# A change to a kernel

A Trainium2 kernel in Tile. Each change is traced through the code before it is run; then its result is given, and at the end why.

## The inputs

From the reference program:

~~~python
kernel_name = 'mk_gnn_preln_d2_gnn_r8_15b216'
~~~

The reference program's inputs, by name, type and shape:

~~~text
x: float32 [12500, 128]
src: int32 [400000]
dst: int32 [400000]
edge_attr_64: float32 [400000, 64]
edge_type_8: int32 [400000]
edge_weight1: float32 [400000, 1]
L0_gnn_We1: float32 [320, 32]
L0_gnn_be1: float32 [32]
L0_gnn_We2: float32 [32, 128]
L0_gnn_be2: float32 [128]
L0_gnn_Wn1: float32 [256, 64]
L0_gnn_bn1: float32 [64]
L0_gnn_Wn2: float32 [64, 128]
L0_gnn_bn2: float32 [128]
L1_gnn_W: float32 [8, 128, 128]
L1_gnn_b: float32 [8, 128]
~~~

## The kernel

This version passes the check below. Parts that the changes do not touch are left out, as marked.

~~~python
from contextlib import ExitStack
import concourse.bass as bass
import concourse.tile as tile
from concourse import mybir
from concourse.bass import ds
from concourse._compat import with_exitstack
F32 = mybir.dt.float32
F32R = mybir.dt.float32r
BF16 = mybir.dt.bfloat16
I32 = mybir.dt.int32
AF = mybir.ActivationFunctionType
OP = mybir.AluOpType
AX = mybir.AxisListType
ENG = mybir.EngineType
PSUM = bass.MemoryType.PSUM
DRAM = bass.MemoryType.DRAM
P = 128
D = 128
DE = 64
R = 8
N = 12500
E = 400000
EPS = 1e-5
NJ = -(-N // P)
NP = P * NJ
GJ = 7
CT = 8
CE = CT * P
SC = 3
ST = SC * CT
NT = -(-E // P)
NC = -(-E // CE)
NS = -(-NC // SC)
NSP = NS + NS % 2
NCP = NSP * SC
NTP = NCP * CT
CR = next(i for i in range(P, 0, -1) if NCP % i == 0)
CQ = NCP // CR
WB = 42
WR = 3 * WB
T0 = 12 * CT
NONE = 16384
LAG = 60
DONE = "done"
LEAST = [(N * s * SC * CE) // E - LAG for s in range(NS)]
@with_exitstack
def gnn_kernel(
    ctx: ExitStack,
    tc: tile.TileContext,
    x: bass.AP,
    src: bass.AP,
    dst_t: bass.AP,
    et: bass.AP,
    ew: bass.AP,
    dst_c: bass.AP,
# ... lines 56 to 61 left out
    wn1: bass.AP,
    bn1: bass.AP,
    wn2: bass.AP,
    bn2: bass.AP,
    w: bass.AP,
    b: bass.AP,
    eye: bass.AP,
    iota: bass.AP,
    nodes: bass.AP,
    least: bass.AP,
    out: bass.AP,
):
    nc = tc.nc
    block = nc.cur_bb
    queues = {}
    def traced():
        return len(block.bb.instructions)
    def in_order(start, *engines):
        for i in block.bb.instructions[start:]:
            if i.engine in engines:
                if i.engine in queues:
                    tc.add_manual_dep(
                        i, queues[i.engine].name,
                        mybir.DependencyInfo(mybir.DependencyClass.NoSync,
                                             mybir.DependencyReason.DATA), reason="in order")
                queues[i.engine] = i
    start = traced()
    const = ctx.enter_context(tc.tile_pool(name="const", bufs=1))
    dram = ctx.enter_context(tc.tile_pool(name="dram", bufs=1, space=DRAM))
    tab_a = dram.tile([NP, 32], F32, name="tab_a")
    tab_cb = dram.tile([NP * 3, 96], BF16, name="tab_cb")
    agg0_d = dram.tile([NP + P, D], F32, name="agg0_d")
    x1_d = dram.tile([NP + P, D], F32, name="x1_d")
    agg_d = dram.tile([NP + P, D], F32, name="agg_d")
    tab_h = dram.tile([NP + P, R * D], F32, name="tab_h")
    rel_d = dram.tile([NCP, CE], BF16, name="rel_d")
    ends_d = dram.tile([2, NCP], F32, name="ends_d")
    span_d = dram.tile([1, NSP], F32, name="span_d")
    ident = const.tile([P, P], F32, name="ident")
    w_node = const.tile([P, P], F32, name="w_node")
    eps_t = const.tile([P, 1], F32, name="eps_t")
    nc.vector.memset(eps_t, EPS)
    src0 = const.tile([P, T0], I32, name="src0")
    src_sb = const.tile([P, NTP], I32, name="src_sb")
    iota_f = const.tile([P, P], F32, name="iota_f")
    nid = const.tile([WR, 1], F32, name="nid")
    nid_b = const.tile([WR, CE], BF16, name="nid_b")
    w_ea = const.tile([P, 64], F32, name="w_ea")
    w_e2 = const.tile([P, 4, D], F32, name="w_e2")
    w_msg = const.tile([P, 64], F32, name="w_msg")
    w_n2 = const.tile([P, 2 * D], F32, name="w_n2")
    b_e1 = const.tile([P, 1], F32, name="b_e1")
    b_e2 = const.tile([P, 1], F32, name="b_e2")
    b_n1 = const.tile([P, 1], F32, name="b_n1")
    b_n2 = const.tile([P, D], F32, name="b_n2")
    w_f = const.tile([P, R * D], F32, name="w_f")
    b_f = const.tile([P, R * D], F32, name="b_f")
    ew_sb = const.tile([P, NTP], F32, name="ew_sb")
    hidx_sb = const.tile([P, NTP], I32, name="hidx_sb")
    rel_t = const.tile([P, NTP], F32, name="rel_t")
    rel_s = const.tile([P, NTP], F32, name="rel_s")
    cidx = const.tile([1, NCP], I32, name="cidx")
    span = const.tile([1, NSP], I32, name="span")
    reach = const.tile([1, NSP], I32, name="reach")
    bad = const.tile([1, 1], I32, name="bad")
    base = const.tile([P, NSP], F32, name="base")
    gpool = ctx.enter_context(tc.tile_pool(name="gather", bufs=1))
# ... lines 129 to 131 left out
    groups, g = [], 0
    while g < NJ:
        n = min(GJ if g else 4, NJ - g)
        groups.append((g, n))
        g += n
    def zero(zeros, table):
        rows = table.rearrange("(p j) d -> p j d", p=P)
        for g in range(0, NJ + 1, 4):
            n = min(4, NJ + 1 - g)
            nc.sync.dma_start(rows[:, g:g + n, :], zeros[:, :n, :])
            yield
    kept = tc.tile_pool(name="n0k", bufs=1)
    keep = kept.__enter__()
    with tc.tile_pool(name="n0", bufs=2) as pool, \
            tc.tile_pool(name="n0_ps", bufs=4, space=PSUM) as psum:
        warm = pool.tile([P, 1], F32, name="warm")
        nc.scalar.activation(warm, eps_t, AF.Sqrt)
        xs = []
        for i, (g, n) in enumerate(groups):
            xg = pool.tile([P, GJ, D], F32, name="xg", bufs=7)
# ... lines 152 to 159 left out
        acbs, xms, quads = [], [], []
        DVE_CENTRES = (0, len(groups) - 2, len(groups) - 1)
        def products():
            i, q, m, hT = quads.pop(0)
            (acb, rs), (g, n) = acbs[i], groups[i]
            pn = psum.tile([P, 4, P], F32, name="pn")
# ... lines 166 to 171 left out
            if q + m == n:
                at = pool.tile([P, GJ, 32], F32, name="at")
# ... lines 174 to 176 left out
        def turned(i):
            n = groups[i][1]
            for q in range(0, n, 4):
                m = min(4, n - q)
                pt = psum.tile([P, 4, P], F32, name="pt")
                for j in range(m):
                    nc.tensor.transpose(pt[:, j, :], xms[i][:, q + j, :], ident)
                hT = pool.tile([P, 4, P], F32, name="hT", bufs=4)
                nc.scalar.activation(hT[:, :m, :], pt[:, :m, :], AF.Relu)
                quads.append((i, q, m, hT))
                if len(quads) > 2:
                    products()
        for i, (xg, (g, n)) in enumerate(zip(xs, groups)):
            if i % 4 == 0:
                g0 = g
                st = pool.tile([P, 4 * GJ, 6], F32, name="st")
                rs = keep.tile([P, 4 * GJ], F32, name=f"rs{g}")
# ... lines 194 to 196 left out
            mean = pool.tile([P, GJ], F32, name="mean", bufs=4)
            nc.vector.tensor_add(mean[:, :n], st[:, k:k + n, 1], st[:, k:k + n, 4])
            nc.vector.tensor_scalar(mean[:, :n], mean[:, :n], 0.5, None, op0=OP.mult)
            xm = pool.tile([P, GJ, D], F32, name="xm", bufs=6)
# ... lines 201 to 203 left out
            if i % 4 == 3 or i == len(groups) - 1:
                m = k + n
                dm = pool.tile([P, 4 * GJ], F32, name="dm")
                nc.vector.tensor_sub(dm[:, :m], st[:, :m, 1], st[:, :m, 4])
                var = pool.tile([P, 4 * GJ], F32, name="var")
                nc.vector.tensor_add(var[:, :m], st[:, :m, 2], st[:, :m, 5])
                sq = pool.tile([P, 4 * GJ], F32, name="sq")
# ... lines 211 to 213 left out
                sd = pool.tile([P, 4 * GJ], F32, name="sd")
                nc.scalar.activation(sd[:, :m], var[:, :m], AF.Sqrt, bias=eps_t, scale=1.0 / D)
                nc.vector.reciprocal(rs[:, :m], sd[:, :m])
            acb = keep.tile([P, n, P], F32, name=f"acb{g}")
# ... lines 218 to 225 left out
    with tc.tile_pool(name="n1", bufs=2) as pool:
# ... lines 227 to 243 left out
        rows = pool.tile([CR, CQ, CE], I32, name="rows", bufs=1)
        nc.sync.dma_start(rows, dst_c.rearrange("(s c) e -> s c e", c=CQ))
        lo = pool.tile([CR, CQ], F32, name="lo", bufs=1)
        hi = pool.tile([CR, CQ], F32, name="hi", bufs=1)
        nc.vector.tensor_reduce(lo, rows, AX.X, OP.min)
        nc.sync.dma_start(ends_d[0:1, :].rearrange("o (s c) -> (o s) c", c=CQ), lo)
        rel = pool.tile([CR, CQ, CE], BF16, name="rel", bufs=1)
        nc.vector.tensor_sub(rel, rows, lo[:, :, None].to_broadcast([CR, CQ, CE]))
        nc.sync.dma_start(rel_d.rearrange("(s c) e -> s c e", c=CQ), rel)
        nc.vector.scalar_tensor_tensor(rows, rows, float(N), rows, op0=OP.is_lt, op1=OP.mult)
        nc.vector.tensor_reduce(hi, rows, AX.X, OP.max)
        nc.sync.dma_start(ends_d[1:2, :].rearrange("o (s c) -> (o s) c", c=CQ), hi)
        for (acb, rs), (g, n) in zip(acbs, groups):
            cb = pool.tile([P, GJ, 96], F32, name="cb")
            nc.vector.tensor_tensor(cb[:, :n, :], acb[:, :, 32:128],
                                    rs[:, :, None].to_broadcast([P, n, 96]), op=OP.mult)
            cs = pool.tile([P, GJ, 3, 96], BF16, name="cs")
            nc.scalar.copy(cs[:, :n, 0, :], cb[:, :n, :])
            nc.vector.tensor_sub(cb[:, :n, :], cb[:, :n, :], cs[:, :n, 0, :])
            nc.scalar.copy(cs[:, :n, 1, :], cb[:, :n, :])
            nc.vector.tensor_sub(cs[:, :n, 2, :], cb[:, :n, :], cs[:, :n, 1, :])
            nc.sync.dma_start(cb_g[:, g:g + n, :],
                              cs[:, :n, :, :].rearrange("p j q d -> p j (q d)"))
        los = pool.tile([1, NCP], F32, name="los", bufs=1)
        his = pool.tile([1, NCP], F32, name="his", bufs=1)
        nc.sync.dma_start(los, ends_d[0:1, :])
        nc.sync.dma_start(his, ends_d[1:2, :])
        slo = pool.tile([1, NSP], F32, name="slo", bufs=1)
        shi = pool.tile([1, NSP], F32, name="shi", bufs=1)
        nc.vector.tensor_scalar(cidx, los, 3.0, None, op0=OP.mult)
        nc.vector.tensor_reduce(slo, los.rearrange("o (s c) -> o s c", c=SC), AX.X, OP.min)
        nc.vector.tensor_reduce(shi, his.rearrange("o (s c) -> o s c", c=SC), AX.X, OP.max)
        nc.vector.tensor_copy(span, slo)
        nc.sync.dma_start(span_d, slo)
        nc.sync.dma_start(base, span_d.to_broadcast([P, NSP]))
        nc.sync.dma_start(rel_s.bitcast(I32), dst_s)
        nc.vector.tensor_sub(rel_s.rearrange("p (s t) -> p s t", t=ST),
                             rel_s.bitcast(I32).rearrange("p (s t) -> p s t", t=ST),
                             base[:, :, None].to_broadcast([P, NSP, ST]))
        nc.sync.dma_start(src_sb, src)
        zeros = pool.tile([P, 4, D], F32, name="zeros", bufs=1)
        nc.vector.memset(zeros, 0.0)
        for _ in zero(zeros, agg0_d):
            pass
        v1 = pool.tile([1, NCP], F32, name="v1", bufs=1)
        vs = pool.tile([1, 3], F32, name="vs", bufs=1)
        nc.vector.scalar_tensor_tensor(v1, his, 1.0 - WB, los, op0=OP.add, op1=OP.subtract)
        nc.vector.tensor_reduce(vs[:, 0:1], v1[:, :NC], AX.X, OP.max)
        v2 = pool.tile([1, NSP], F32, name="v2", bufs=1)
        nc.vector.tensor_sub(v2, shi, slo)
        nc.vector.tensor_scalar(reach, v2, 1.0, None, op0=OP.add)
        nc.vector.tensor_scalar(v2, v2, 1.0 - P, None, op0=OP.add)
        nc.vector.tensor_reduce(vs[:, 1:2], v2[:, :NS], AX.X, OP.max)
        v3 = pool.tile([1, NS], F32, name="v3", bufs=1)
        nc.sync.dma_start(v3, least)
        nc.vector.tensor_sub(v3, v3, slo[:, :NS])
        nc.vector.tensor_reduce(vs[:, 2:3], v3, AX.X, OP.max)
        vm = pool.tile([1, 1], F32, name="vm", bufs=1)
        nc.vector.tensor_reduce(vm, vs, AX.X, OP.max)
        nc.vector.tensor_scalar(bad, vm, 0.0, None, op0=OP.is_gt)
    kept.__exit__(None, None, None)
    in_order(start, ENG.SP)
    def gather_a(idx):
        gb = gpool.tile([P, CT, 32], F32, name="gb", bufs=16)
        for t in range(CT):
            nc.gpsimd.indirect_dma_start(
                out=gb[:, t, :], out_offset=None, in_=tab_a,
                in_offset=bass.IndirectOffsetOnAxis(ap=idx(t), axis=0))
        return gb
    class Edges:
        def __init__(self, pool, psum):
            self.pool, self.psum = pool, psum
        def load(self, c, row):
            self.eat = self.pool.tile([P, 512], F32, name="eat", bufs=5)
            nc.sync.dma_start(self.eat, ea[ds(c, 1), :, :].rearrange("o k e -> (o k) e"))
            self.win = self.pool.tile([WR, 96], BF16, name="win", bufs=8)
            nc.sync.dma_start(self.win, tab_cb[ds(row, WR), :])
        def load_rel(self, c):
            self.relb = self.pool.tile([WR, CE], BF16, name="relb", bufs=4)
            nc.sync.dma_start(self.relb, rel_d[c:c + 1, :].to_broadcast([WR, CE]))
        def ends_T(self):
            self.ohT = self.pool.tile([WR, CE], BF16, name="ohT", bufs=4)
            nc.vector.tensor_tensor(self.ohT, self.relb, nid_b, op=OP.is_equal)
        def ends_T_of(self, c, node):
            dstb = self.pool.tile([WR, CE], I32, name="dstb")
            nc.sync.dma_start(dstb, dst_c[ds(c, 1), :].to_broadcast([WR, CE]))
            self.ohT = self.pool.tile([WR, CE], BF16, name="ohT", bufs=4)
            nc.vector.tensor_scalar(self.ohT, dstb, node, None, op0=OP.is_equal)
        def first(self, gb):
            agT = self.pool.tile([P, 256], F32, name="agT", bufs=2)
            nc.vector.transpose(agT, gb.rearrange("p t f -> p (t f)"))
            pre = self.psum.tile([P, 256], F32, name="pre")
            for i in range(2):
                nc.tensor.matmul(pre[64 * i:64 * i + 64, :], w_ea,
                                 self.eat[:, 256 * i:256 * i + 256], start=True, stop=False)
            for a in range(4):
                nc.tensor.matmul(pre[32 * a:32 * a + 32, :], self.win[:, 64:96],
                                 self.ohT[:, 256 * a:256 * a + 256], start=False, stop=True)
            z = self.pool.tile([P, 256], F32, name="z", bufs=2)
            nc.vector.tensor_add(z, pre, agT)
            self.h1 = self.pool.tile([P, 256], F32, name="h1", bufs=2)
            nc.scalar.activation(self.h1, z, AF.Relu, bias=b_e1)
        def second(self):
            self.em = []
            for h in range(2):
                pm = self.psum.tile([P, 512], F32, name=f"pm{h}")
                for i in range(2):
                    a = 2 * h + i
                    nc.tensor.matmul(pm[:, 256 * i:256 * i + 256], w_e2[:, a, :], self.h1,
                                     start=True, stop=True)
                em = self.pool.tile([P, 512], F32, name=f"em{h}", bufs=2)
                nc.scalar.activation(em, pm, AF.Relu, bias=b_e2)
                self.em.append(em)
        def third(self):
            u = self.psum.tile([P, 512], F32, name="u")
            for h in range(2):
                nc.tensor.matmul(u[64 * h:64 * h + 64, :], self.win[:, 0:64],
                                 self.ohT[:, 512 * h:512 * h + 512], start=True, stop=False)
            for h in range(2):
                nc.tensor.matmul(u[64 * h:64 * h + 64, :], w_msg, self.em[h],
                                 start=False, stop=True)
            self.h2 = self.pool.tile([P, 512], F32, name="h2", bufs=2)
            nc.scalar.activation(self.h2, u, AF.Relu, bias=b_n1)
        def fourth(self):
            self.nm = self.pool.tile([P, CT, 2, D], F32R, name="nm", bufs=2)
            vs = []
            for k in range(2):
                pq = self.psum.tile([P, 4, D], F32, name=f"pq{k}")
                for i in range(2):
                    nc.tensor.matmul(pq[:, 2 * i:2 * i + 2, :],
                                     self.h2[:, P * (2 * k + i):P * (2 * k + i) + P], w_n2,
                                     start=True, stop=True)
                v = self.pool.tile([P, 4, D], F32, name="v", bufs=2)
                nc.vector.tensor_add(v, pq, b_n2[:, None, :].to_broadcast([P, 4, D]))
                nc.scalar.activation(self.nm[:, 4 * k:4 * k + 4, 0, :], v, AF.Relu)
                vs.append(v)
            for k, v in enumerate(vs):
                nm = self.nm[:, 4 * k:4 * k + 4, :, :]
                nc.vector.scalar_tensor_tensor(nm[:, :, 1, :], v, 0.0, nm[:, :, 0, :],
                                               op0=OP.max, op1=OP.subtract)
        def ends(self, rel):
            self.oh = self.pool.tile([P, CT, P], F32R, name="oh", bufs=2)
            nc.vector.tensor_tensor(self.oh, iota_f[:, None, :].to_broadcast([P, CT, P]),
                                    rel[:, :, None].to_broadcast([P, CT, P]), op=OP.is_equal)
        def fifth(self, acc, start, stop):
            for i in range(CT):
                nc.tensor.matmul(acc, self.oh[:, i, :],
                                 self.nm[:, i, :, :].rearrange("p q d -> p (q d)"),
                                 start=(start and i == 0), stop=(stop and i == CT - 1))
    def window0(pool, row, n):
        aw = pool.tile([P, D], F32, name="aw0", bufs=2)
        nc.sync.dma_start(aw[:n, :], agg0_d[ds(row, n), :])
        return aw
    def add0(pool, aw, acc, n):
        a2 = pool.tile([P, D], F32, name="a20", bufs=2)
        nc.vector.tensor_add(a2[:n, :], aw[:n, :], acc[:n, 0:D])
        nc.vector.tensor_add(a2[:n, :], a2[:n, :], acc[:n, D:2 * D])
        return a2
    def deviation(pool, xt):
        st = pool.tile([P, 6], F32, name="st1", bufs=3)
        nc.vector.bn_stats(st, xt)
        mv = pool.tile([P, 2], F32, name="mv1", bufs=3)
        nc.vector.bn_aggr(mv, st)
        sd = pool.tile([P, 1], F32, name="sd1", bufs=3)
        nc.scalar.activation(sd, mv[:, 1:2], AF.Sqrt, bias=eps_t)
        return mv, sd
    def normed(pool, xt, mv, sd):
        rs = pool.tile([P, 1], F32, name="rs1", bufs=3)
        nc.vector.reciprocal(rs, sd)
        t = pool.tile([P, D], F32, name="t1", bufs=3)
        nc.vector.tensor_scalar(t, xt, mv[:, 0:1], rs, op0=OP.subtract, op1=OP.mult)
        return t
    def plus_normed(pool, xt, mv, sd):
        x0 = pool.tile([P, D], F32, name="x0", bufs=3)
        nc.vector.scalar_tensor_tensor(x0, normed(pool, xt, mv, sd), 0.0, xt,
                                       op0=OP.max, op1=OP.add)
        return x0
    def rows_h(pool, psum, row, x0, aw, banks):
        x1 = pool.tile([P, D], F32, name="x1", bufs=3)
        nc.vector.tensor_add(x1, x0, aw)
        nc.sync.dma_start(x1_d[ds(row, P), :], x1)
        nc.sync.dma_start(out[ds(row, P), :], x1)
        mv, sd = deviation(pool, x1)
        yield
        t = normed(pool, x1, mv, sd)
        yield
        pt = psum.tile([P, 512], F32, name=banks[0])
        nc.tensor.transpose(pt[:, 0:P], t, ident)
        hT = pool.tile([P, P], F32, name="hT1", bufs=3)
        nc.scalar.activation(hT, pt[:, 0:P], AF.Relu)
        ht = pool.tile([P, R * D], F32, name="ht1", bufs=3)
        phs = [None, None]
        for k in range(3):
            yield
            if k:
                cols = slice(512 * (k - 1), 512 * k)
                nc.vector.tensor_add(ht[:, cols], phs[k - 1], b_f[:, cols])
                nc.sync.dma_start(tab_h[ds(row, P), cols], ht[:, cols])
            if k < 2:
                phs[k] = psum.tile([P, 512], F32, name=banks[1 + k])
                nc.tensor.matmul(phs[k], hT, w_f[:, 512 * k:512 * k + 512], start=True, stop=True)
    def table_h(pool, psum, row, banks=("ph", "ph", "ph")):
        xt = pool.tile([P, D], F32, name="xt", bufs=3)
        nc.sync.dma_start(xt, x[ds(row, P), :])
        aw = pool.tile([P, D], F32, name="aw1")
        nc.sync.dma_start(aw, agg0_d[ds(row, P), :])
        yield
        mv, sd = deviation(pool, xt)
        yield
        x0 = plus_normed(pool, xt, mv, sd)
        yield from rows_h(pool, psum, row, x0, aw, banks)
    with tc.tile_pool(name="e0", bufs=2) as pool, \
            tc.tile_pool(name="e0_ps", bufs=1, space=PSUM) as psum:
        start = traced()
        chunks, accs, work = {}, {}, []
        waiting = []
        active = []
        begun = 0
        def tables(upto):
            first = begun + len(waiting)
            waiting.extend(range(first, upto))
        def start_one(banks=("ph", "ph", "ph")):
            nonlocal begun
            active.append([table_h(pool, psum, waiting.pop(0) * P, banks), 0])
            begun += 1
            go_on(active[-1])
        def go_on(one):
            one[1] += 1
            if next(one[0], DONE) is DONE:
                active.remove(one)
        def node_steps():
            for one in list(active):
                go_on(one)
            if waiting and (not active or active[-1][1] > (3 if len(waiting) > 1 else 4)):
                start_one()
        def load(c):
            e = Edges(pool, psum)
            row = nc.values_load(cidx[0:1, c:c + 1], engines=[ENG.SP], min_val=0,
                                 max_val=3 * (N - 1),
                                 skip_runtime_bounds_check_because="a chunk's least dst is a node")
            e.load_rel(c)
            e.load(c, nc.s_assert_within(
                row, 0, 3 * (NP - WB), skip_runtime_bounds_check_because="WB < NP - N"))
            chunks[c] = e
        def prepare():
            zeros = pool.tile([P, 4, D], F32, name="zeros", bufs=1)
            nc.vector.memset(zeros, 0.0)
            nc.sync.dma_start(w_f.rearrange("i (r o) -> i r o", r=R), w.rearrange("r i o -> i r o"))
            nc.sync.dma_start(b_f, b.to_broadcast([P, R * D]))
            yield
            nc.sync.dma_start(hidx_sb, et)
            yield
            nc.sync.dma_start(rel_t.bitcast(I32), dst_t)
            yield
            nc.sync.dma_start(ew_sb, ew)
            nc.vector.scalar_tensor_tensor(hidx_sb, src_sb, float(R), hidx_sb,
                                           op0=OP.mult, op1=OP.add)
            yield
            nc.vector.tensor_sub(rel_t.rearrange("p (s t) -> p s t", t=ST),
                                 rel_t.bitcast(I32).rearrange("p (s t) -> p s t", t=ST),
                                 base[:, :, None].to_broadcast([P, NSP, ST]))
            nc.sync.dma_start(x1_d[NP:NP + P, :], zeros[:, 0, :])
            yield from zero(zeros, agg_d)
        def sum_up(c):
            s, k = divmod(c, SC)
            if k == 0:
                row = nc.values_load(
                    span[0:1, s:s + 1], engines=[ENG.SP], min_val=0, max_val=N - 1,
                    skip_runtime_bounds_check_because="a span's least dst is a node")
                x0 = None
                if s == NS - 1:
                    xt = pool.tile([P, D], F32, name="xt", bufs=3)
                    nc.sync.dma_start(xt, x[ds(row, P), :])
                    x0 = plus_normed(pool, xt, *deviation(pool, xt))
                accs[s] = row, window0(pool, row, P), x0, psum.tile([P, 2 * D], F32, name="acc")
            row, aw, x0, acc = accs[s]
            stop = k == SC - 1 or c == NC - 1
            chunks.pop(c).fifth(acc, k == 0, stop)
            if not stop:
                return
            a2 = add0(pool, aw, acc, P)
            if s < NS - 1:
                nc.sync.dma_start(agg0_d[ds(row, P), :], a2)
                tables(NJ if s == NS - 2 else max(0, LEAST[s + 1] // P))
            else:
                active.insert(0, [rows_h(pool, psum, row, x0, a2, ("pre", "pq0", "pq1")), 0])
                while active:
                    for one in list(active):
                        go_on(one)
        def fourth(c):
            chunks[c].fourth()
        def ends_T(c):
            if c < NC:
                chunks[c].ends_T()
        prepared = prepare()
        AHEAD = 3
        for i in range(-AHEAD, NC + 1):
            if 0 <= i + AHEAD < NC:
                load(i + AHEAD)
            if i < 0:
                continue
            new, old = i < NC, 0 < i
            if i == 0:
                ends_T(0)
            if i == NC - 1:
                fourth(i - 1)
                sum_up(i - 1)
                old = False
                while active or len(waiting) > 2:
                    if not active:
                        start_one()
                    go_on(active[0])
                spare = [("ph", "pm0", "pm1"), ("u", "ph", "u")]
                while waiting:
                    start_one(spare.pop(0))
            if new:
                gb = gather_a(lambda t: (src0 if i * CT < T0 else src_sb)[
                    :, i * CT + t:i * CT + t + 1])
                chunks[i].first(gb)
            if old:
                fourth(i - 1)
            if new:
                chunks[i].second()
                ends_T(i + 1)
                chunks[i].ends(rel_s[:, i * CT:(i + 1) * CT])
            if i == NC - 1:
                for one in active:
                    while one[1] < 4:
                        go_on(one)
            if old:
                sum_up(i - 1)
            if new:
                chunks[i].third()
            if i < NC - 1:
                node_steps()
            if i > 4:
                next(prepared, None)
        in_order(start, ENG.SP, ENG.DVE, ENG.Activation, ENG.PE)
    tab_hr = tab_h[0:NP, :].rearrange("n (r o) -> (n r) o", r=R)
    def gather_h(pool, idx):
        hg = pool.tile([P, D], F32, name="hg", bufs=24)
        nc.gpsimd.indirect_dma_start(
            out=hg, out_offset=None, in_=tab_hr,
            in_offset=bass.IndirectOffsetOnAxis(ap=idx, axis=0))
        return hg
    def sums(pool, iota_p, acc, hg, rel, ew_t, start, stop):
        oh = pool.tile([P, P], F32, name="oh1", bufs=4)
        nc.vector.tensor_scalar(oh, iota_p, rel, ew_t, op0=OP.is_equal, op1=OP.mult)
        nc.tensor.matmul(acc, oh, hg, start=start, stop=stop)
    def add_out(pool, acc, row):
        aw = pool.tile([P, D], F32, name="aw")
        nc.sync.dma_start(aw, agg_d[ds(row, P), :])
        xw = pool.tile([P, D], F32, name="xw1")
        nc.sync.dma_start(xw, x1_d[ds(row, P), :])
        a2 = pool.tile([P, D], F32, name="a2")
        nc.vector.tensor_add(a2, aw, acc)
        nc.sync.dma_start(agg_d[ds(row, P), :], a2)
        o = pool.tile([P, D], F32, name="o")
        nc.vector.scalar_tensor_tensor(o, a2, 0.0, xw, op0=OP.max, op1=OP.add)
        nc.sync.dma_start(out[ds(row, P), :], o)
    with tc.tile_pool(name="e1", bufs=2) as pool, \
            tc.tile_pool(name="e1_io", bufs=1, space=PSUM) as iop, \
            tc.tile_pool(name="e1_acc", bufs=2, space=PSUM) as accp:
        iota_p = iop.tile([P, P], F32, name="iota_p")
        nc.scalar.copy(iota_p, iota_f)
        for s in range(NS):
            row = nc.values_load(
                span[0:1, s:s + 1], engines=[ENG.SP], min_val=0, max_val=N - 1,
                skip_runtime_bounds_check_because="a span's least dst is a node")
            acc = accp.tile([P, D], F32, name="acc1")
            t1 = min(NT, (s + 1) * ST)
            for t in range(s * ST, t1):
                hg = gather_h(pool, hidx_sb[:, t:t + 1])
                sums(pool, iota_p, acc, hg, rel_t[:, t:t + 1], ew_sb[:, t:t + 1],
                     t == s * ST, t == t1 - 1)
            add_out(pool, acc, row)
    def windows(step, layer):
        with tc.For_i(0, NS, 1) as s:
            far = nc.values_load(
                reach[0:1, ds(s, 1)], min_val=1, max_val=N,
                skip_runtime_bounds_check_because="a span's dst are nodes")
            least_dst = nc.values_load(
                span[0:1, ds(s, 1)], engines=[ENG.SP], min_val=0, max_val=N - 1,
                skip_runtime_bounds_check_because="a span's least dst is a node")
            body = layer(s)
            with tc.For_i(0, far, step) as off:
                body(nc.s_assert_within(
                    least_dst + off, 0, N - 1,
                    skip_runtime_bounds_check_because="a window starts no later than a dst"))
    def span_of(pool, s, name, v, dtype):
        c = pool.tile([P, ST], dtype, name=name)
        nc.vector.tensor_copy(c, v[:, ds(s * ST, ST)])
        return c
    def again():
        with tc.tile_pool(name="g0", bufs=1) as pool:
            zeros = pool.tile([P, 4, D], F32, name="zeros")
            nc.vector.memset(zeros, 0.0)
            for table in (agg0_d, agg_d):
                for _ in zero(zeros, table):
                    pass
        with tc.tile_pool(name="g1", bufs=2) as pool, \
                tc.tile_pool(name="g1_ps", bufs=1, space=PSUM) as psum:
            def layer0(s):
                srci = span_of(pool, s, "srci", src_sb, I32)
                rel = span_of(pool, s, "rel0", rel_s, F32)
                node = pool.tile([WR, 1], F32, name="node")
                nc.vector.tensor_add(node, nid, base[0:WR, ds(s, 1)])
                def body(row):
                    acc = psum.tile([P, 2 * D], F32, name="acc")
                    for k in range(SC):
                        c = s * SC + k
                        e = Edges(pool, psum)
                        e.load(c, row * 3)
                        e.ends_T_of(c, node)
                        e.first(gather_a(lambda t: srci[:, k * CT + t:k * CT + t + 1]))
                        e.second()
                        e.third()
                        e.fourth()
                        e.ends(rel[:, k * CT:(k + 1) * CT])
                        e.fifth(acc, k == 0, k == SC - 1)
                    a2 = add0(pool, window0(pool, row, WB), acc, WB)
                    nc.sync.dma_start(agg0_d[ds(row, WB), :], a2[:WB, :])
                    nc.vector.tensor_scalar(node, node, float(WB), None, op0=OP.add)
                    nc.vector.tensor_scalar(rel, rel, -float(WB), None, op0=OP.add)
                return body
            windows(WB, layer0)
            with tc.For_i(0, NP, P) as row:
                for _ in table_h(pool, psum, row):
                    pass
        with tc.tile_pool(name="g2", bufs=2) as pool, \
                tc.tile_pool(name="g2_acc", bufs=2, space=PSUM) as accp:
            def layer1(s):
                hidx = span_of(pool, s, "hidx", hidx_sb, I32)
                ews = span_of(pool, s, "ews", ew_sb, F32)
                rel = span_of(pool, s, "rel1", rel_t, F32)
                def body(row):
                    acc = accp.tile([P, D], F32, name="acc1")
                    for t in range(ST):
                        sums(pool, iota_f, acc, gather_h(pool, hidx[:, t:t + 1]),
                             rel[:, t:t + 1], ews[:, t:t + 1], t == 0, t == ST - 1)
                    add_out(pool, acc, row)
                    nc.vector.tensor_scalar(rel, rel, -float(P), None, op0=OP.add)
                return body
            windows(P, layer1)
    flag = nc.values_load(bad[0:1, 0:1], min_val=0, max_val=1,
                          skip_runtime_bounds_check_because="it is 0 or 1")
    with tc.If(flag > 0):
        again()
def arrays_of(a):
    import numpy as np
    def pad(v, n, fill):
        p = np.full((n,) + v.shape[1:], fill, v.dtype)
        p[:len(v)] = v
        return p
    def by_tile(v):
        return v.reshape(NTP, P).T
    n = NTP * P
    src = pad(a["src"], n, 0)
    dst = pad(a["dst"], n, NONE)
    et = pad(a["edge_type_8"], n, 0)
    ew = pad(a["edge_weight1"].reshape(-1), n, 0)
    ea = pad(a["edge_attr_64"], NS * SC * CE, 0)
    g = {k[7:]: v for k, v in a.items() if k.startswith("L0_gnn_")}
    given = {
        "x": pad(a["x"], NP + P, 0),
        "src": by_tile(src),
        "dst_t": by_tile(dst),
        "et": by_tile(et),
        "ew": by_tile(ew),
        "dst_c": dst.reshape(NCP, CT, 4, 32).transpose(0, 2, 1, 3).reshape(NCP, CE),
        "dst_s": dst.reshape(NCP, 2, 4, 2, 2, 32).transpose(2, 5, 0, 4, 1, 3).reshape(P, NTP),
        "ea": ea.reshape(NS * SC, CT, 2, 2, 32, DE).transpose(0, 3, 5, 2, 1, 4)
                .reshape(NS * SC, P, 512),
        "we1": g["We1"],
        "be1": g["be1"].reshape(-1, 1),
        "we2": g["We2"],
        "be2": g["be2"].reshape(-1, 1),
        "wn1": g["Wn1"],
        "bn1": g["bn1"].reshape(-1, 1),
        "wn2": g["Wn2"],
        "bn2": g["bn2"].reshape(1, -1),
        "w": a["L1_gnn_W"],
        "b": a["L1_gnn_b"].reshape(1, -1),
        "eye": np.eye(P, dtype=np.float32),
        "iota": np.tile(np.arange(P, dtype=np.float32), (P, 1)),
        "nodes": (np.arange(WR) // 3).astype(np.float32).reshape(-1, 1),
        "least": np.asarray(LEAST, np.float32).reshape(1, -1),
    }
    return {f"in_{k}": np.ascontiguousarray(v) for k, v in given.items()}
def kernel(**inputs):
    import numpy as np
    import concourse.bacc as bacc
    from concourse.bass_utils import run_bass_kernel_spmd
    arrays = arrays_of({k: np.asarray(v) for k, v in inputs.items()})
    nc = bacc.Bacc("TRN2", target_bir_lowering=False, num_devices=1)
    args = [nc.dram_tensor(name, v.shape, mybir.dt.from_np(v.dtype), kind="ExternalInput").ap()
            for name, v in arrays.items()]
    args.append(nc.dram_tensor("out_0", (NP + P, D), F32, kind="ExternalOutput").ap())
    with tile.TileContext(nc) as tc:
        gnn_kernel(tc, *args)
    r = run_bass_kernel_spmd(nc, [arrays], core_ids=[0])
    return r.results[0]["out_0"][:N]
~~~

## The check

Each version is built for the chip and then run in the instruction-level simulator with its race detector on. The run must end, and the outputs must be finite and agree with the reference within bounds. A version can fail by a data race, a semaphore race, a deadlock, NaN or inf, wrong values, a read of memory that it has not written, or a refusal by the build. The simulator fills memory that was never written with NaN and refuses most reads of bytes that still belong to an earlier tile. Tile gives a tile its slot at its first write; tiles of one tag take their slots in the order in which the code first writes them, while other ready work may be reordered; a deadlock over slots is found when the kernel is built. The race detector takes semaphore waits and drains, with what follows from them, as order. Queue order serves between TensorE's matmuls and transposes, except in the row-tile case below; on another engine it does not order a compute instruction's write after an earlier compute instruction's read, whatever the distance. It also counts as data races, when nothing orders them, two engines on one PSUM bank and 32-partition quadrant, reads included; two matmuls from different row tiles of one tiling mode into one bank and quadrant; and two Pool instructions in which different Q7 cores both read or both write the same 16 partitions, the cores being counted from each operand's start partition. A wait on an engine's compute instruction covers its earlier compute instructions. Most reads of SBUF or PSUM bytes last written under another tensor's name are refused, padding included.

## Change 1, to the kernel above

~~~diff
--- before.py
+++ after.py
@@ -40,9 +40,6 @@
 WR = 3 * WB
 T0 = 12 * CT
 NONE = 16384
-LAG = 60
-DONE = "done"
-LEAST = [(N * s * SC * CE) // E - LAG for s in range(NS)]
 @with_exitstack
 def gnn_kernel(
     ctx: ExitStack,
@@ -68,7 +65,6 @@
     eye: bass.AP,
     iota: bass.AP,
     nodes: bass.AP,
-    least: bass.AP,
     out: bass.AP,
 ):
     nc = tc.nc
@@ -253,17 +249,22 @@
         nc.vector.scalar_tensor_tensor(rows, rows, float(N), rows, op0=OP.is_lt, op1=OP.mult)
         nc.vector.tensor_reduce(hi, rows, AX.X, OP.max)
         nc.sync.dma_start(ends_d[1:2, :].rearrange("o (s c) -> (o s) c", c=CQ), hi)
-        for (acb, rs), (g, n) in zip(acbs, groups):
-            cb = pool.tile([P, GJ, 96], F32, name="cb")
+        nc.sync.dma_start(src_sb, src)
+        def split(i):
+            (acb, rs), (g, n) = acbs[i], groups[i]
+            cb = pool.tile([P, GJ, 96], F32, name="cb", bufs=3)
             nc.vector.tensor_tensor(cb[:, :n, :], acb[:, :, 32:128],
                                     rs[:, :, None].to_broadcast([P, n, 96]), op=OP.mult)
-            cs = pool.tile([P, GJ, 3, 96], BF16, name="cs")
+            cs = pool.tile([P, GJ, 3, 96], BF16, name="cs", bufs=3)
             nc.scalar.copy(cs[:, :n, 0, :], cb[:, :n, :])
             nc.vector.tensor_sub(cb[:, :n, :], cb[:, :n, :], cs[:, :n, 0, :])
             nc.scalar.copy(cs[:, :n, 1, :], cb[:, :n, :])
             nc.vector.tensor_sub(cs[:, :n, 2, :], cb[:, :n, :], cs[:, :n, 1, :])
             nc.sync.dma_start(cb_g[:, g:g + n, :],
                               cs[:, :n, :, :].rearrange("p j q d -> p j (q d)"))
+        half = len(groups) // 2
+        for i in range(half):
+            split(i)
         los = pool.tile([1, NCP], F32, name="los", bufs=1)
         his = pool.tile([1, NCP], F32, name="his", bufs=1)
         nc.sync.dma_start(los, ends_d[0:1, :])
@@ -275,18 +276,16 @@
         nc.vector.tensor_reduce(shi, his.rearrange("o (s c) -> o s c", c=SC), AX.X, OP.max)
         nc.vector.tensor_copy(span, slo)
         nc.sync.dma_start(span_d, slo)
+        nc.sync.dma_start(rel_s.bitcast(I32), dst_s)
+        for i in range(half, len(groups) - 1):
+            split(i)
         nc.sync.dma_start(base, span_d.to_broadcast([P, NSP]))
-        nc.sync.dma_start(rel_s.bitcast(I32), dst_s)
         nc.vector.tensor_sub(rel_s.rearrange("p (s t) -> p s t", t=ST),
                              rel_s.bitcast(I32).rearrange("p (s t) -> p s t", t=ST),
                              base[:, :, None].to_broadcast([P, NSP, ST]))
-        nc.sync.dma_start(src_sb, src)
-        zeros = pool.tile([P, 4, D], F32, name="zeros", bufs=1)
-        nc.vector.memset(zeros, 0.0)
-        for _ in zero(zeros, agg0_d):
-            pass
+        split(len(groups) - 1)
         v1 = pool.tile([1, NCP], F32, name="v1", bufs=1)
-        vs = pool.tile([1, 3], F32, name="vs", bufs=1)
+        vs = pool.tile([1, 5], F32, name="vs", bufs=1)
         nc.vector.scalar_tensor_tensor(v1, his, 1.0 - WB, los, op0=OP.add, op1=OP.subtract)
         nc.vector.tensor_reduce(vs[:, 0:1], v1[:, :NC], AX.X, OP.max)
         v2 = pool.tile([1, NSP], F32, name="v2", bufs=1)
@@ -294,10 +293,13 @@
         nc.vector.tensor_scalar(reach, v2, 1.0, None, op0=OP.add)
         nc.vector.tensor_scalar(v2, v2, 1.0 - P, None, op0=OP.add)
         nc.vector.tensor_reduce(vs[:, 1:2], v2[:, :NS], AX.X, OP.max)
-        v3 = pool.tile([1, NS], F32, name="v3", bufs=1)
-        nc.sync.dma_start(v3, least)
-        nc.vector.tensor_sub(v3, v3, slo[:, :NS])
+        v3 = pool.tile([1, NS - 1], F32, name="v3", bufs=1)
+        nc.vector.tensor_sub(v3, slo[:, 1:NS], slo[:, :NS - 1])
+        nc.vector.tensor_scalar(v3, v3, -float(P), None, op0=OP.add)
         nc.vector.tensor_reduce(vs[:, 2:3], v3, AX.X, OP.max)
+        nc.vector.tensor_copy(vs[:, 3:4], slo[:, 0:1])
+        nc.vector.tensor_scalar(vs[:, 4:5], slo[:, NS - 1:NS], -1.0, float(N - P),
+                                op0=OP.mult, op1=OP.add)
         vm = pool.tile([1, 1], F32, name="vm", bufs=1)
         nc.vector.tensor_reduce(vm, vs, AX.X, OP.max)
         nc.vector.tensor_scalar(bad, vm, 0.0, None, op0=OP.is_gt)
@@ -414,12 +416,12 @@
         nc.vector.tensor_scalar(t, xt, mv[:, 0:1], rs, op0=OP.subtract, op1=OP.mult)
         return t
     def plus_normed(pool, xt, mv, sd):
-        x0 = pool.tile([P, D], F32, name="x0", bufs=3)
+        x0 = pool.tile([P, D], F32, name="x0")
         nc.vector.scalar_tensor_tensor(x0, normed(pool, xt, mv, sd), 0.0, xt,
                                        op0=OP.max, op1=OP.add)
         return x0
     def rows_h(pool, psum, row, x0, aw, banks):
-        x1 = pool.tile([P, D], F32, name="x1", bufs=3)
+        x1 = pool.tile([P, D], F32, name="x1", bufs=2)
         nc.vector.tensor_add(x1, x0, aw)
         nc.sync.dma_start(x1_d[ds(row, P), :], x1)
         nc.sync.dma_start(out[ds(row, P), :], x1)
@@ -429,9 +431,9 @@
         yield
         pt = psum.tile([P, 512], F32, name=banks[0])
         nc.tensor.transpose(pt[:, 0:P], t, ident)
-        hT = pool.tile([P, P], F32, name="hT1", bufs=3)
+        hT = pool.tile([P, P], F32, name="hT1", bufs=2)
         nc.scalar.activation(hT, pt[:, 0:P], AF.Relu)
-        ht = pool.tile([P, R * D], F32, name="ht1", bufs=3)
+        ht = pool.tile([P, R * D], F32, name="ht1", bufs=2)
         phs = [None, None]
         for k in range(3):
             yield
@@ -442,40 +444,14 @@
             if k < 2:
                 phs[k] = psum.tile([P, 512], F32, name=banks[1 + k])
                 nc.tensor.matmul(phs[k], hT, w_f[:, 512 * k:512 * k + 512], start=True, stop=True)
-    def table_h(pool, psum, row, banks=("ph", "ph", "ph")):
-        xt = pool.tile([P, D], F32, name="xt", bufs=3)
-        nc.sync.dma_start(xt, x[ds(row, P), :])
-        aw = pool.tile([P, D], F32, name="aw1")
-        nc.sync.dma_start(aw, agg0_d[ds(row, P), :])
-        yield
-        mv, sd = deviation(pool, xt)
-        yield
-        x0 = plus_normed(pool, xt, mv, sd)
-        yield from rows_h(pool, psum, row, x0, aw, banks)
     with tc.tile_pool(name="e0", bufs=2) as pool, \
             tc.tile_pool(name="e0_ps", bufs=1, space=PSUM) as psum:
         start = traced()
-        chunks, accs, work = {}, {}, []
-        waiting = []
+        chunks, spans = {}, {}
         active = []
-        begun = 0
-        def tables(upto):
-            first = begun + len(waiting)
-            waiting.extend(range(first, upto))
-        def start_one(banks=("ph", "ph", "ph")):
-            nonlocal begun
-            active.append([table_h(pool, psum, waiting.pop(0) * P, banks), 0])
-            begun += 1
-            go_on(active[-1])
-        def go_on(one):
-            one[1] += 1
-            if next(one[0], DONE) is DONE:
-                active.remove(one)
-        def node_steps():
-            for one in list(active):
-                go_on(one)
-            if waiting and (not active or active[-1][1] > (3 if len(waiting) > 1 else 4)):
-                start_one()
+        def node_step():
+            if active and next(active[0], "done") == "done":
+                active.pop(0)
         def load(c):
             e = Edges(pool, psum)
             row = nc.values_load(cidx[0:1, c:c + 1], engines=[ENG.SP], min_val=0,
@@ -486,8 +462,6 @@
                 row, 0, 3 * (NP - WB), skip_runtime_bounds_check_because="WB < NP - N"))
             chunks[c] = e
         def prepare():
-            zeros = pool.tile([P, 4, D], F32, name="zeros", bufs=1)
-            nc.vector.memset(zeros, 0.0)
             nc.sync.dma_start(w_f.rearrange("i (r o) -> i r o", r=R), w.rearrange("r i o -> i r o"))
             nc.sync.dma_start(b_f, b.to_broadcast([P, R * D]))
             yield
@@ -504,80 +478,83 @@
                                  base[:, :, None].to_broadcast([P, NSP, ST]))
             nc.sync.dma_start(x1_d[NP:NP + P, :], zeros[:, 0, :])
             yield from zero(zeros, agg_d)
+        class Span:
+            def __init__(self, s):
+                self.row = nc.values_load(
+                    span[0:1, s:s + 1], engines=[ENG.SP], min_val=0, max_val=N - 1,
+                    skip_runtime_bounds_check_because="a span's least dst is a node")
+                self.xt = pool.tile([P, D], F32, name="xt")
+                nc.sync.dma_start(self.xt, x[ds(self.row, P), :])
+            def deviate(self):
+                self.mv, self.sd = deviation(pool, self.xt)
+            def begin(self):
+                self.x0 = plus_normed(pool, self.xt, self.mv, self.sd)
+                self.aw = window0(pool, self.row, P)
+            def end(self, more):
+                a2 = add0(pool, self.aw, self.acc, P)
+                if more:
+                    nc.sync.dma_start(agg0_d[ds(self.row, P), :], a2)
+                active.append(rows_h(pool, psum, self.row, self.x0, a2,
+                                     ("ph", "ph", "ph") if more else ("pre", "pm0", "pm1")))
+                node_step()
         def sum_up(c):
             s, k = divmod(c, SC)
+            of = spans[s]
             if k == 0:
-                row = nc.values_load(
-                    span[0:1, s:s + 1], engines=[ENG.SP], min_val=0, max_val=N - 1,
-                    skip_runtime_bounds_check_because="a span's least dst is a node")
-                x0 = None
-                if s == NS - 1:
-                    xt = pool.tile([P, D], F32, name="xt", bufs=3)
-                    nc.sync.dma_start(xt, x[ds(row, P), :])
-                    x0 = plus_normed(pool, xt, *deviation(pool, xt))
-                accs[s] = row, window0(pool, row, P), x0, psum.tile([P, 2 * D], F32, name="acc")
-            row, aw, x0, acc = accs[s]
+                of.acc = psum.tile([P, 2 * D], F32, name="acc")
             stop = k == SC - 1 or c == NC - 1
-            chunks.pop(c).fifth(acc, k == 0, stop)
-            if not stop:
-                return
-            a2 = add0(pool, aw, acc, P)
-            if s < NS - 1:
-                nc.sync.dma_start(agg0_d[ds(row, P), :], a2)
-                tables(NJ if s == NS - 2 else max(0, LEAST[s + 1] // P))
-            else:
-                active.insert(0, [rows_h(pool, psum, row, x0, a2, ("pre", "pq0", "pq1")), 0])
-                while active:
-                    for one in list(active):
-                        go_on(one)
-        def fourth(c):
-            chunks[c].fourth()
+            chunks.pop(c).fifth(of.acc, k == 0, stop)
+            if stop:
+                spans.pop(s).end(s < NS - 1)
         def ends_T(c):
             if c < NC:
                 chunks[c].ends_T()
         prepared = prepare()
         AHEAD = 3
-        for i in range(-AHEAD, NC + 1):
-            if 0 <= i + AHEAD < NC:
+        for c in range(min(AHEAD, NC)):
+            load(c)
+        zeros = pool.tile([P, 4, D], F32, name="zeros", bufs=1)
+        nc.vector.memset(zeros, 0.0)
+        for _ in zero(zeros, agg0_d):
+            pass
+        ends_T(0)
+        for i in range(NC + 1):
+            if i + AHEAD < NC:
                 load(i + AHEAD)
-            if i < 0:
-                continue
-            new, old = i < NC, 0 < i
-            if i == 0:
-                ends_T(0)
+            new, old, s = i < NC, 0 < i, i // SC
+            opens = new and i % SC == 0
+            if opens:
+                spans[s] = Span(s)
             if i == NC - 1:
-                fourth(i - 1)
+                chunks[i - 1].fourth()
                 sum_up(i - 1)
                 old = False
-                while active or len(waiting) > 2:
-                    if not active:
-                        start_one()
-                    go_on(active[0])
-                spare = [("ph", "pm0", "pm1"), ("u", "ph", "u")]
-                while waiting:
-                    start_one(spare.pop(0))
             if new:
                 gb = gather_a(lambda t: (src0 if i * CT < T0 else src_sb)[
                     :, i * CT + t:i * CT + t + 1])
                 chunks[i].first(gb)
             if old:
-                fourth(i - 1)
+                chunks[i - 1].fourth()
+            node_step()
+            if opens:
+                spans[s].deviate()
             if new:
                 chunks[i].second()
                 ends_T(i + 1)
                 chunks[i].ends(rel_s[:, i * CT:(i + 1) * CT])
             if i == NC - 1:
-                for one in active:
-                    while one[1] < 4:
-                        go_on(one)
+                node_step()
             if old:
                 sum_up(i - 1)
             if new:
                 chunks[i].third()
-            if i < NC - 1:
-                node_steps()
+            if opens:
+                spans[s].begin()
+            node_step()
             if i > 4:
                 next(prepared, None)
+        while active:
+            node_step()
         in_order(start, ENG.SP, ENG.DVE, ENG.Activation, ENG.PE)
     tab_hr = tab_h[0:NP, :].rearrange("n (r o) -> (n r) o", r=R)
     def gather_h(pool, idx):
@@ -668,7 +645,10 @@
                 return body
             windows(WB, layer0)
             with tc.For_i(0, NP, P) as row:
-                for _ in table_h(pool, psum, row):
+                xt = pool.tile([P, D], F32, name="xt")
+                nc.sync.dma_start(xt, x[ds(row, P), :])
+                x0 = plus_normed(pool, xt, *deviation(pool, xt))
+                for _ in rows_h(pool, psum, row, x0, window0(pool, row, P), ("ph", "ph", "ph")):
                     pass
         with tc.tile_pool(name="g2", bufs=2) as pool, \
                 tc.tile_pool(name="g2_acc", bufs=2, space=PSUM) as accp:
@@ -727,7 +707,6 @@
         "eye": np.eye(P, dtype=np.float32),
         "iota": np.tile(np.arange(P, dtype=np.float32), (P, 1)),
         "nodes": (np.arange(WR) // 3).astype(np.float32).reshape(-1, 1),
-        "least": np.asarray(LEAST, np.float32).reshape(1, -1),
     }
     return {f"in_{k}": np.ascontiguousarray(v) for k, v in given.items()}
 def kernel(**inputs):
~~~

### Trace

1. Hunks in order.
 - `LAG`, `DONE`, `LEAST`, argument `least` and array entry `"least"` go.
 - n1: `src_sb` loads earlier. The cb/cs loop becomes `split(i)`, with `bufs=3` for tags `cb` and `cs`, run in three parts around the span and base work. The agg0_d zeroing leaves n1.
 - `vs` widens to five. `v3` becomes the differences of `slo`, and columns 3 and 4 are new.
 - Tags `x0`, `x1`, `hT1`, `ht1` drop to two slots.
 - `table_h` and its scheduler go. `class Span` computes `rows_h` on each span's own window.
 - e0 zeroes agg0_d from a `zeros` tile that `prepare` now shares.
 - The `again()` loop inlines the table work.

2. Constants: NC=391, NS=131, NSP=132, NCP=396, NTP=3168, NJ=98, NP=12544. Chunk 390 is alone in span 130, since 390 = 130·3.

3. Names. Do removed names survive? `DONE` was used only in `go_on`, which is removed; the new code compares with `"done"`, and bare yields give None. `least` sat between `nodes` and `out` in the signature and came last, after `nodes`, in the dict, so positional order holds. `zeros` in `prepare` is now the enclosing variable; e0 assigns it before `next(prepared)` first runs at i=5. The n1 `zeros` has no remaining use.

4. Do windows cover every node? Span s writes x1_d, out and tab_h at rows `row..row+127`, row=slo[s]. A gap needs slo[s+1]-slo[s] > 128, slo[0] > 0 or slo[130] < 12372. Those are `vs[:, 2:3]`, `vs[:, 3:4]` and `vs[:, 4:5]` (= -slo+12372), each tested `> 0`. A span is 3072 edges, about 96 nodes with sorted dst, and span 130 starts near node 12480. No flag is expected, and node 0 averages 32 edges. All five columns of `vs` are written before the reduce. `v3` is [1,130] against `slo[:, 1:131]` and `slo[:, :130]`. With a flag, e1 could gather unwritten tab_h rows, but that needs unusual data.

5. Is a row's last written value complete? A node n seen in span s with n ≥ slo[s+1] has n < slo[s]+128 ≤ slo[s+1]+128, so span s+1 rewrites it after adding its own edges. A node below slo[s+1] gets no later edge. Partial rows are overwritten in order; x1_d, out and tab_h are writes that Tile tracks, as it already did for the dynamic `out[ds(row, P), :]` in `add_out`.

6. Does `window0` read too early? At i=3, span 1 opens: Span(1) loads xt, `sum_up(2)` calls `end` for span 0, which issues `nc.sync.dma_start(agg0_d[ds(self.row, P), :], a2)`, and only later does `spans[s].begin()` read agg0_d. At i=0, begin follows the zeroing. At i=390, `sum_up(389)` runs early and begin(130) after it. Tile's DRAM dependency turns each order into a wait. Closed.

7. Is the generator step count enough? `rows_h` needs six `next` calls, the sixth finishing. Span 0 ends at i=3: call 1 in `end`, 2 at that iteration's end, 3 and 4 at i=4, 5 and 6 at i=5. At i=6 active is empty before the next end. At the tail, span 129 gets calls 1 to 4 at i=390 and 5 after `fourth` at i=391. `end(False)` appends span 130, and its node_step finishes span 129 instead. Span 130 then starts at the iteration's closing step, still holding a2 in the second `a20` slot. The final while loop drains it.

8. Slots, given that `in_order` pins SP, DVE, Activation and PE.
 - `xt`: written at opening, last read in begin of the same trip. Two suffice.
 - `aw0` of s+1 is first written after add0 of s. `x0` of s+1 is written after x1 of s was formed in `end`.
 - `mv1`/`sd1`: deviate(s+1) and rows_h(s) coexist, two of three slots.
 - `x1`, `hT1`, `ht1`: a generator finishes before the next starts, and DMA drains need only the other slot.
 - `eat` holds c to c+3, four of five; `relb` and `ohT` are unchanged.
 No first write precedes in code order the read that frees its slot, so no cycle appears.

9. PSUM. Tags pre, pm0, pm1, u, pq0, pq1, acc, ph are eight banks at bufs=1. In `ph`, pt is read by the Relu in call 3, the first matmul comes in call 4, its add in call 5 before the second matmul, and the last add in call 6. Span 130 uses pre, pm0, pm1 after `first(390)` and `second(390)` were consumed. `acc` of s+1 is first written at i=3s+4, after add0 of s at 3s+3. Tile supplies the cross-engine waits.

10. Unwritten memory. A last window from 12480 reaches row 12607. x is padded to 12672, `zero` covers agg0_d's 128·99 rows, and x1_d is written by the very window that `add_out` reads. Do tab_h rows past 12499 matter? Gather indices come from src < N, with pads at 0. Chunks 391 and 392 are pads: they carry 16384, but cidx is not loaded there.

11. n1 order. `base` still loads after `span_d` is written, and the rel_s subtraction follows both loads. `src_sb` has its one writer, earlier. `cb` and `cs` with three slots rotate in code order; the cb_g DMA reads cs before reuse.

12. Space. Printed const tiles come to about 82.8 KB, gb 16.4 KB, acb and rs about 50.6 KB. n1 printed is rows 16384, rel 8192, cb 8064, cs 12096, small tiles about 7 KB. That is about 201.5 KB against about 212,800 bytes; the Trainium skill's SBUF page gives ≈208 KiB usable. The change adds 6720 and frees 2048. Lines 129-131 and 227-243 are left out, so the exact total cannot be formed. e0 stays near 195 KB and shrinks.

13. `again()`: xt, x0, `window0` under `aw0`, and rows_h drained within each For_i trip; tags fit the eight banks already counted. The new [1,1] copy and the two-immediate tensor_scalar are legal on VectorE.

14. Weighing: the riskiest new access is the early `window0` read of agg0_d, closed by `sum_up` standing before `begin()` in each opening trip. Coverage is closed by the three new flags. What remains is the n1 space that unseen lines could consume, and data that raises a flag. The forecast is a pass.

Verdict before the run: it passes the check (chance of passing: 82 in 100).

### Result

The version read memory that it had not written, or went out of bounds.

~~~text
RuntimeError: Attempt to read data for sbuf tensor w_f_86 (id: 22) accessed memory that's uninitialized
~~~

## Trying a fix

The message names the const tile `w_f`, read in SBUF before any write. Its only load is in the first part of `prepare`, which `if i > 4:` first runs at the end of trip 5. Span 0 ends at i=3: `end` makes call 1 of `rows_h`, the closing `node_step()` call 2. Trip 4 makes calls 3 and 4, and call 4 issues the matmul on `w_f`. Call 5, early in trip 5, adds `b_f`, loaded just as late. Replacing `table_h` by a `rows_h` at each span's end moved the first use ahead of the kept gate, so no earlier write existed to wait for. A repair must trace the `w_f` load before call 4 and the `b_f` load before call 5. Opening the gate at i=SC does so without delaying the spans, and mends `b_f` too.

~~~diff
--- before.py
+++ after.py
@@ -552,5 +552,5 @@
                 spans[s].begin()
             node_step()
-            if i > 4:
+            if i >= SC:
                 next(prepared, None)
         while active:
~~~

Both loads are now traced at the end of trip 3, one trip before the `w_f` matmul and two before the first `b_f` add, so Tile has writes to wait for. `zeros`, `src_sb` and `base` are all written earlier, so the other parts of `prepare` can also move up two trips. No tile or byte is added. The remaining risk is a fault later in the run that this stop hid, such as in the last span's tail. Chance of passing: 88 in 100.

The patched version passed the check.

The run confirms that opening the gate at trip 3 lets the whole check pass; the patched version was not run on a chip. It cures the fault: both constants are now loaded before their first reads, and every span keeps its own `rows_h`. It gives up only the later start, since all parts of `prepare` are traced two trips sooner. No second place needs mending in the printed code.

## Why change 1 failed

The rule, from the code and the message: an access traced before the writer gets no wait on it. Tile can only order the later load after the read.

Before the change, `LEAST` held the first table back to trip 6 (132 // 128 = 1, after 36 // 128 = 0). The pace also sufficed: `table_h` reads `w_f` in its sixth call, one call per trip.

A chip would form span 0's rows of `tab_h` from whatever bytes SBUF held, which are wrong unless they happen to be the weights and the bias, and rows below span 1's start are not rewritten by later spans in e0 (not run).

The trace in hindsight. Step 14 is where it went wrong: its list of what remains leaves out the constants that `prepare` loads late. Steps 3, 7 and 9 held the facts. Step 7 counted "3 and 4 at i=4, 5 and 6 at i=5", step 9 said "the first matmul comes in call 4", and step 3 noted that `next(prepared)` "first runs at i=5". Each count is right, but they were never set side by side.

Step 7 asked only whether the generator drains, and step 9 only about banks. It was assumed that `w_f` and `b_f` were already loaded. Step 10, on unwritten memory, visited DRAM tables and skipped SBUF constants.

The printed `prepare()` shows both loads before its first `yield`, and the guard `if i > 4` stands in the loop. Step 3 checked the removed names without noting that the removed schedule had kept the reads of `w_f` after the load. Step 14 therefore ranked the wrong access as riskiest. The patched version moves only that guard.

To carry over. When a change moves a staged consumer earlier or a writer later, find the place in trace order of the first read of every tile that is written lazily elsewhere, and compare it with the place of the write, within one loop trip too. A removed scheduling threshold or a slower pace may have been what kept that order.
